# A change to a kernel

A Trainium2 kernel in Tile for eight cores. Each change is traced through the code before it is run; then its result is given, and at the end why.

## The inputs

From the reference program:

~~~python
kernel_name = 'mk_conv_seq_d2_conv_nhwc64_3f072b'
~~~

The reference program's inputs, by name, type and shape, before any split over the cores:

~~~text
x: bfloat16 [2, 256, 64, 64]
L0_conv_w_theta: bfloat16 [128, 256]
L0_conv_b_theta: bfloat16 [128]
L0_conv_w_phi: bfloat16 [128, 256]
L0_conv_b_phi: bfloat16 [128]
L0_conv_w_g: bfloat16 [128, 256]
L0_conv_b_g: bfloat16 [128]
L0_conv_w_out: bfloat16 [256, 128]
L0_conv_b_out: bfloat16 [256]
L1_conv_norm1_g: bfloat16 [256]
L1_conv_norm1_b: bfloat16 [256]
L1_conv_qkv_w: bfloat16 [768, 256]
L1_conv_qkv_b: bfloat16 [768]
L1_conv_rpb_table: bfloat16 [225, 8]
L1_conv_proj_w: bfloat16 [256, 256]
L1_conv_proj_b: bfloat16 [256]
L1_conv_gaze_w: bfloat16 [9, 9, 1, 256]
L1_conv_gaze_b: bfloat16 [256]
L1_conv_norm2_g: bfloat16 [256]
L1_conv_norm2_b: bfloat16 [256]
L1_conv_fc1_w: bfloat16 [1024, 256]
L1_conv_fc1_b: bfloat16 [1024]
L1_conv_fc2_w: bfloat16 [256, 1024]
L1_conv_fc2_b: bfloat16 [256]
~~~

## The kernel

This version passes the check below.

~~~python
import numpy as np
import ml_dtypes
import concourse.bass as bass
from concourse import mybir
from concourse.kernels.custom_comms.mesh import tile_mesh_allgather_device, tile_mesh_alltoall_device
BF = mybir.dt.bfloat16
F32 = mybir.dt.float32
ALU = mybir.AluOpType
AF = mybir.ActivationFunctionType
AX = mybir.AxisListType
GROUPS = [list(range(8))]
UNIT = 904
RATE = 430
SWITCH = 107
LAG = 200
LO, HI = 1e-30, 1e30
def input_shard_spec():
    return {"L1_conv_gaze_w": (None, None, None, ("core_a", "core_b", "hbm"))}
def _perm_tables():
    ident = np.eye(128, dtype=np.float32)
    J = np.zeros((128, 128), np.float32)
    for par in range(2):
        for x in range(64):
            nx, wx = divmod(x, 8)
            J[par * 64 + 63 - (wx * 8 + nx), par * 64 + x] = 1
    return np.stack([ident, J], axis=1).astype(ml_dtypes.bfloat16)
def kernel(tc, ins, outs):
    nc = tc.nc
    with nc.allow_non_contiguous_dma("layout loads"), nc.allow_low_precision("bf16 compute"):
        _Kernel(tc, ins, outs).run()
class _Kernel:
    def __init__(self, tc, ins, outs):
        self.tc, self.nc, self.ins, self.out = tc, tc.nc, ins, outs[0]
    def run(self):
        tc = self.tc
        from contextlib import ExitStack
        with ExitStack() as st:
            P = lambda **k: st.enter_context(tc.tile_pool(**k))
            self.c1 = P(name="c1", bufs=1)
            self.w2 = P(name="w2", bufs=2)
            self.w4 = P(name="w4", bufs=4)
            self.dr = P(name="dr", bufs=1, space=bass.MemoryType.DRAM)
            self.ps = P(name="ps", bufs=2, space=bass.MemoryType.PSUM)
            self.pa = P(name="pa", bufs=1, space=bass.MemoryType.PSUM)
            self.rr = 0
            self.only = None
            self.first = []
            self.tail = False
            self.chains = []
            self.credit = 0.0
            self.now = 0.0
            self.clk = {}
            self.banks = [0.0, 0.0]
            self.used = 0
            self.kv = [[], []]
            self.kvt = [None, None]
            self.a0 = [None, None]
            self.L = [dict(b=0), dict(b=1)]
            PE, ACT, DVE = mybir.EngineType.PE, mybir.EngineType.Activation, mybir.EngineType.DVE
            self.setup_a()
            self.theta(0)
            for _ in self.proj_chunk(0):
                pass
            with tc.manual_schedule(engines={PE, ACT, DVE}):
                self.body()
    def body(self):
        parts = [(0, 0, 4), (0, 4, 2), (0, 6, 2), (1, 0, 4), (1, 4, 2), (1, 6, 2)]
        ev = {k[:2]: dict(done=False, t=0.0) for k in parts}
        pj = self.chain(self.proj_gen())
        sc = self.chain(self.setup_c(), pj)
        po = self.chain(self.proj_own(), pj)
        th = self.chain(self.theta_gen(1), po)
        s00 = self.chain(self.stage1(0, 0, 4), ev[0, 0], sc)
        sd = self.chain(self.setup_d(), sc, th)
        s04 = self.chain(self.stage1(0, 4, 2), ev[0, 4], sc)
        s06 = self.chain(self.stage1(0, 6, 2, send=0), ev[0, 6], sc, s04)
        a0 = self.chain(self.attn(0), s00, s04, s06)
        c0 = self.chain(self.conv(0), s00, s06)
        s10 = self.chain(self.stage1(1, 0, 4), ev[1, 0], s06, pri=1)
        s14 = self.chain(self.stage1(1, 4, 2), ev[1, 4], s10, pri=1)
        p0 = [self.chain(self.proj(0, q), a0, c0, pri=3) for q in range(2)]
        self.first = [s14]
        s16 = self.chain(self.stage1(1, 6, 2, send=0), ev[1, 6], s10, pri=0)
        m0 = [self.chain(self.mlp_h(0, q), ev[1, 6], p0[q], pri=4) for q in range(2)]
        a1 = self.chain(self.attn(1), s16, s14, *m0, pri=2)
        c1 = self.chain(self.conv(1), s16, c0, pri=1)
        for q in range(2):
            self.chain(self.mlp_o(0, q), m0[q], pri=5)
        for q in range(2):
            p = self.chain(self.proj(1, q), a1, c1, pri=0)
            h = self.chain(self.mlp_h(1, q), p, pri=1)
            self.chain(self.mlp_o(1, q), h, pri=2)
        self.stream(parts, ev, {1: [pj], 3: [po, sc, th]})
        self.tail = True
        self.drain()
    def chain(self, gen, *after, pri=0):
        c = dict(gen=gen, after=after, done=False, t=0.0, ready=0.0, last=None, pri=pri, hold=False)
        self.chains.append(c)
        return c
    def able(self, c):
        return all(d["done"] for d in c["after"])
    def start_time(self, c):
        return max([c["ready"]] + [d["t"] for d in c["after"]])
    def advance(self, c, now):
        self.used = 0
        try:
            cost = c["gen"].send(c["last"])
        except StopIteration:
            c["done"] = True
            self.chains.remove(c)
            return 0
        t = now
        tb = None
        for k, v in cost.items():
            if k == "lat":
                t += v
            elif k in ("until", "hold"):
                pass
            elif k == "bg":
                self.clk["pool"] = max(self.clk.get("pool", 0), t) + v
            else:
                if k == "pe" and self.tail:
                    v *= 1.4
                t = max(self.clk.get(k, 0), t) + v
                self.clk[k] = t
                if k != "pe" and tb is None:
                    tb = t
        c["hold"] = cost.get("hold", False)
        for _ in range(self.used):
            self.banks.pop(0)
            self.banks.append(tb or t)
        c["t"] = c["last"] = t
        c["ready"] = cost.get("until", t + LAG)
        return cost.get("pe", 0)
    def step(self, rate):
        self.now += UNIT
        self.credit = min(self.credit + rate, 700.0)
        first = True
        while self.credit > 0:
            for c in self.chains:
                if (self.able(c) and self.start_time(c) <= self.now and self.banks[0] <= self.now + 200
                        and self.clk.get("dve", 0) <= self.now + 1200):
                    break
            else:
                return
            if first:
                self.credit -= SWITCH
            first = False
            self.credit -= self.advance(c, self.now)
    def drain(self, only=None):
        while self.chains:
            cs = [c for c in self.chains if self.able(c) and (only is None or c in only)]
            if not cs:
                break
            t = max(min(self.start_time(c) for c in cs), self.clk.get("pe", 0))
            c = min((c for c in cs if self.start_time(c) <= t), key=lambda c: c["pri"])
            self.advance(c, self.start_time(c))
    def bank(self, dtype=F32):
        if self.only is not None:
            return self.only
        n = 512 if dtype == F32 else 1024
        self.used += 1
        if not self.tail:
            return self.ps.tile([128, n], dtype, tag="ox", name="ox")
        self.rr += 1
        which = self.rr % 3
        if which == 0:
            return self.ps.tile([128, n], dtype, tag="ox", name="ox")
        if which == 1:
            return self.pa.tile([128, n], dtype, tag="acc%d" % (self.rr // 3 % 2), name="oxa")
        return self.ps.tile([128, n], dtype, tag="S", name="oxs")
    def transposes(self, blocks, evac):
        nc = self.nc
        t = self.bank(BF)
        for i, a in enumerate(blocks):
            nc.tensor.transpose(t[:, i * 128:(i + 1) * 128], a, self.ident)
        evac(t[:, :len(blocks) * 128])
    def setup_a(self):
        nc, ins, c1 = self.nc, self.ins, self.c1
        tab = nc.inline_tensor(_perm_tables(), name="permtab")
        pt = c1.tile([128, 2, 128], BF, name="permt")
        nc.scalar.dma_start(out=pt[:], in_=tab[:, :, :])
        self.ident, self.J = pt[:, 0, :], pt[:, 1, :]
        wn = {}
        for nm in ("theta", "phi", "g"):
            wn[nm] = c1.tile([128, 256], BF, name="wn_" + nm)
            nc.scalar.dma_start(out=wn[nm][:], in_=ins["L0_conv_w_" + nm][:, :])
        self.bbc = {}
        for nm in ("theta", "phi"):
            t = c1.tile([128, 128], BF, name="bbc_" + nm)
            nc.scalar.dma_start(out=t[:], in_=ins["L0_conv_b_" + nm][:].partition_broadcast(128))
            self.bbc[nm] = t
        t = c1.tile([128, 1], BF, name="bg")
        nc.scalar.dma_start(out=t[:], in_=ins["L0_conv_b_g"][:].unsqueeze(1))
        self.load_x()
        self.load_w()
        self.setup_b()
        self.mhalf = c1.tile([128, 4], F32, name="mhalf")
        nc.vector.memset(self.mhalf[:], -0.5)
        self.wT = {}
        for nm in ("theta", "phi", "g"):
            wt = c1.tile([128, 2, 128], BF, name="wt_" + nm)
            self.transposes([wn[nm][:, k * 128:(k + 1) * 128] for k in range(2)],
                            lambda p, wt=wt: nc.vector.tensor_copy(wt[:].rearrange("p a b -> p (a b)"), p))
            self.wT[nm] = wt
        self.bg = c1.tile([128, 1], F32, name="bg32")
        nc.vector.tensor_copy(self.bg[:], t[:])
    def load_x(self):
        nc = self.nc
        pid = nc.sync.partition_id()
        xs = self.ins["x"].rearrange("b (k p) h w -> b p k h w", p=128)
        xt = [self.c1.tile([128, 2, 8, 64], BF, name="xo%d" % b) for b in range(2)]
        for k in range(2):
            nc.sync.dma_start(out=xt[0][:, k], in_=xs[0][:, k, bass.ds(pid * 8, 8), :])
        self.xo = [t[:].rearrange("p k h w -> p k (h w)") for t in xt]
        self.xk = []
        xk = self.c1.tile([128, 8, 2, 512], BF, tag="big", name="xk")
        for q in range(8):
            t = xk[:, q]
            nc.sync.dma_start(out=t, in_=xs[0][:, :, q * 8:(q + 1) * 8, :].rearrange("p k h w -> p k (h w)"))
            self.xk.append(t)
        for k in range(2):
            nc.sync.dma_start(out=xt[1][:, k], in_=xs[1][:, k, bass.ds(pid * 8, 8), :])
    def theta(self, b):
        for _ in self.theta_gen(b):
            pass
    def theta_gen(self, b):
        nc = self.nc
        if b == 0:
            self.thT = []
        thT = self.c1.tile([128, 8, 128], BF, name="thT%d" % b)
        self.thT.append(thT)
        xo = self.xo[b]
        for half in range(2):
            p = self.bank()
            for h in range(4):
                for k in range(2):
                    r = half * 4 + h
                    for d in range(2):
                        nc.tensor.matmul(p[d * 64:d * 64 + 64, h * 128:(h + 1) * 128], xo[:, k, r * 64:(r + 1) * 64],
                                         self.wT["theta"][:, k, :], start=(k == 0), stop=(k == 1))
            nc.vector.tensor_tensor(thT[:, half * 4:half * 4 + 4], p[:].rearrange("p (a c) -> p a c", a=4),
                                    self.bbc["theta"][:].unsqueeze(1).to_broadcast([128, 4, 128]), ALU.add)
            yield dict(pe=430, dve=600)
    def keys_values(self, x, ph, g):
        nc = self.nc
        p = self.bank()
        for i in range(4):
            for k in range(2):
                nc.tensor.matmul(p[:, i * 128:(i + 1) * 128], x[:, k, i * 128:(i + 1) * 128],
                                 self.wT["phi"][:, k, :], start=(k == 0), stop=(k == 1))
        nc.vector.tensor_tensor(ph, p[:].rearrange("p (a c) -> p a c", a=4),
                                self.bbc["phi"][:].unsqueeze(1).to_broadcast([128, 4, 128]), ALU.add)
        yield dict(pe=430, dve=600, until=0)
        p = self.bank()
        for k in range(2):
            nc.tensor.matmul(p[:], self.wT["g"][:, k, :], x[:, k, :], start=(k == 0), stop=(k == 1))
        nc.vector.memset(g[:, :, 64:65], 1.0)
        nc.vector.tensor_scalar(g[:, :, 0:64], p[:].rearrange("p (a c) -> p a c", a=8), self.bg[:], None, ALU.add)
        yield dict(pe=430, dve=680, until=0)
    def proj_chunk(self, q):
        if q == 0:
            self.kv0 = self.c1.tile([128, 8, 1032], BF, tag="kv0", name="kv0")
            self.kvt[0] = self.kv0
        kv = self.kv0[:, q]
        ph = kv[:, 0:512].rearrange("p (a c) -> p a c", a=4)
        g = kv[:, 512:1032].rearrange("p (a c) -> p a c", a=8)
        self.kv[0].append((ph, g))
        yield from self.keys_values(self.xk[q], ph, g)
    def proj_gen(self):
        for q in range(1, 8):
            yield from self.proj_chunk(q)
    def proj_own(self):
        own = self.c1.tile([128, 1032], BF, name="kvown")
        yield from self.keys_values(self.xo[1], own[:, 0:512].rearrange("p (a c) -> p a c", a=4),
                                   own[:, 512:1032].rearrange("p (a c) -> p a c", a=8))
        ev = self.c1.tile([128, 8, 1032], BF, tag="big", name="kvall")
        self.kvt[1] = ev
        tile_mesh_allgather_device(self.tc, ev[:], own[:], "R p f -> S p R f", replica_groups=GROUPS)
        for q in range(8):
            self.kv[1].append((ev[:, q, 0:512].rearrange("p (a c) -> p a c", a=4),
                               ev[:, q, 512:1032].rearrange("p (a c) -> p a c", a=8)))
    def stream(self, parts, ev, need):
        nc = self.nc
        units = [(p, u) for p in parts for u in range(32 * p[2] // 4)]
        pend = []
        acc = {}
        def av(p, u, P):
            b, r0, nr = p
            npr = 4 // nr
            if u == 0:
                acc[p] = [self.pa.tile([128, nr, 65], F32, tag="acc%d" % r, name="acc") for r in range(2)]
            for pr in range(npr):
                for j in range(2):
                    h = (u * npr + pr) * 2 + j
                    g = self.kv[b][h // 8][1]
                    for nt in range(nr):
                        for r in range(2):
                            nc.tensor.matmul(acc[p][r][:, nt, :], P[r * 64:(r + 1) * 64, j, (pr * nr + nt) * 128:(pr * nr + nt + 1) * 128],
                                             g[r * 64:(r + 1) * 64, h % 8, :], start=(h == 0 and nt == 0),
                                             stop=(h == 63 and nt == nr - 1), skip_group_check=True)
            if u == 8 * nr - 1:
                self.finish_part(p, acc.pop(p), ev[p[:2]])
        for n, (p, u) in enumerate(units):
            b, r0, nr = p
            npr = 4 // nr
            if u == 0:
                if need.get(parts.index(p)):
                    self.drain(need[parts.index(p)])
                if r0 == 0:
                    self.a0[b] = self.c1.tile([128, 8, 65], F32, name="a0_%d" % b)
                    self.L[b]["oT"] = self.c1.tile([128, 8, 64], BF, name="oT%d" % b)
            S = self.ps.tile([128, 2, 512], F32, tag="S", name="S")
            for pr in range(npr):
                for r in range(2):
                    h = (u * npr + pr) * 2 + r
                    ph = self.kv[b][h // 8][0]
                    nc.tensor.matmul(S[:, r, pr * nr * 128:(pr + 1) * nr * 128], ph[r * 64:(r + 1) * 64, (h % 8) // 2, :],
                                     self.thT[b][r * 64:(r + 1) * 64, r0:r0 + nr].rearrange("p a c -> p (a c)"), start=True, stop=True)
            P = self.w4.tile([128, 2, 512], BF, name="P")
            nc.scalar.activation(P[:].rearrange("p a c -> p (a c)"), S[:].rearrange("p a c -> p (a c)"), AF.Exp)
            pend.append((p, u, P))
            if len(pend) > 2:
                av(*pend.pop(0))
            if not any(q == 8 * o[2] - 1 for o, q, _ in pend[:2]) or n == len(units) - 1:
                self.step(RATE)
            else:
                self.now += UNIT
                self.credit += RATE
        for it in pend:
            av(*it)
    def finish_part(self, p, acc, event):
        nc = self.nc
        b, r0, nr = p
        rs = slice(r0, r0 + nr)
        a0 = self.a0[b]
        nc.vector.tensor_copy(a0[:, rs], acc[0][:])
        nc.vector.tensor_tensor(a0[:, rs], a0[:, rs], acc[1][:], ALU.add)
        self.normalise(b, rs)
        if r0 == 0:
            self.ok = self.c1.tile([128, 2, 8], BF, tag="ok", name="ok")
        nc.vector.tensor_scalar(self.ok[:, 0, rs], a0[:, rs, 64], LO, None, ALU.is_ge)
        nc.vector.tensor_scalar(self.ok[:, 1, rs], a0[:, rs, 64], HI, None, ALU.is_le)
        event["done"] = True
        event["t"] = self.clk["dve"] = max(self.clk.get("dve", 0), self.now) + 1200
    def normalise(self, b, rs):
        nc = self.nc
        rl = self.w2.tile([128, 8, 1], F32, name="rl")
        nc.vector.reciprocal(rl[:, rs], self.a0[b][:, rs, 64:65])
        nc.vector.tensor_tensor(self.L[b]["oT"][:, rs, :], self.a0[b][:, rs, 0:64],
                                rl[:, rs].to_broadcast([128, rs.stop - rs.start, 64]), ALU.mult)
    def count(self):
        nc = self.nc
        t = self.bank()
        nc.tensor.matmul(t[0:1, 0:16], self.onec[:], self.ok[:].rearrange("p a c -> p (a c)"), start=True, stop=True)
        self.flag = self.c1.tile([1, 1], mybir.dt.int32, tag="flag", name="flag")
        cnt = self.w2.tile([1, 1], F32, name="cnt")
        nc.vector.tensor_reduce(cnt[:], t[0:1, 0:16], AX.X, ALU.add)
        nc.vector.tensor_copy(self.flag[:], cnt[:])
    def guard(self, b):
        tc, nc, c1 = self.tc, self.nc, self.c1
        kv = self.kvt[b]
        for c in list(self.chains):
            while c["hold"] and not c["done"]:
                self.advance(c, self.now)
        val = nc.values_load(self.flag[0:1, 0:1], min_val=0, max_val=2048)
        with tc.If(val < 2048):
            w = self.ps.tile([128, 512], F32, tag="ox", name="gw")
            thr = c1.tile([128, 128], BF, tag="gthr", name="thr")
            m = c1.tile([128, 1], F32, tag="gm", name="m")
            mt = c1.tile([128, 1], F32, tag="gmt", name="mt")
            mb = c1.tile([128, 1], BF, tag="gmb", name="mb")
            mr = c1.tile([1, 128], BF, tag="gmr", name="mr")
            s = c1.tile([128, 65], F32, tag="gs65", name="s65")
            P = c1.tile([128, 512], BF, tag="gP", name="gP")
            kc = c1.tile([128, 1032], BF, tag="gkc", name="kc")
            chunk = lambda q: nc.vector.tensor_copy(kc[:], kv[:, bass.ds(q, 1), :].rearrange("p a c -> p (a c)"))
            with tc.For_i(0, 8) as i:
                nc.vector.tensor_copy(thr[:], self.thT[b][:, bass.ds(i, 1), :].rearrange("p a c -> p (a c)"))
                nc.vector.memset(m[:], -3.0e38)
                nc.vector.memset(s[:], 0.0)
                with tc.For_i(0, 8) as q:
                    chunk(q)
                    for r in range(2):
                        h = slice(r * 64, (r + 1) * 64)
                        nc.tensor.matmul(w[:], thr[h, :], kc[h, 0:512], start=True, stop=True)
                        nc.vector.tensor_reduce(mt[:], w[:], AX.X, ALU.max)
                        nc.vector.tensor_tensor(m[:], m[:], mt[:], ALU.max)
                nc.vector.tensor_scalar(mb[:], m[:], -1.0, None, ALU.mult)
                nc.tensor.matmul(w[0:1, 0:128], mb[:], self.ident, start=True, stop=True)
                nc.vector.tensor_copy(mr[:], w[0:1, 0:128])
                with tc.For_i(0, 8) as q:
                    chunk(q)
                    for r in range(2):
                        h = slice(r * 64, (r + 1) * 64)
                        for a in range(4):
                            o = w[:, a * 128:(a + 1) * 128]
                            nc.tensor.matmul(o, kc[h, a * 128:(a + 1) * 128], thr[h, :], start=(a == 0), stop=False, skip_group_check=True)
                            nc.tensor.matmul(o, self.ones[:], mr[:], start=False, stop=True, skip_group_check=True)
                        nc.scalar.activation(P[:], w[:], AF.Exp)
                        for a in range(4):
                            g = 512 + (2 * a + r) * 65
                            nc.tensor.matmul(w[:, 0:65], P[:, a * 128:(a + 1) * 128], kc[:, g:g + 65], start=(a == 0), stop=(a == 3))
                        nc.vector.tensor_tensor(s[:], s[:], w[:, 0:65], ALU.add)
                nc.vector.tensor_copy(self.a0[b][:, bass.ds(i, 1), :].rearrange("p a c -> p (a c)"), s[:])
            self.normalise(b, slice(0, 8))
            self.only = w
            for r0 in (0, 4):
                for _ in self.stage1(b, r0, 4):
                    pass
            self.only = None
    def col(self, name, n):
        t = self.c1.tile([128, n], BF, name="cb_" + name)
        self.nc.sync.dma_start(out=t[:], in_=self.ins[name][:].rearrange("(k p) -> p k", p=128))
        return t
    def bcast(self, name, off, n):
        t = self.c1.tile([128, n], BF, name="bc_" + name)
        self.nc.sync.dma_start(out=t[:], in_=self.ins[name][off:off + n].partition_broadcast(128))
        return t
    def setup_b(self):
        nc, ins, c1 = self.nc, self.ins, self.c1
        dma = nc.sync.dma_start
        self.kbd = [c1.tile([128, 2, 8, 4, 64], BF, name="kbd%d" % b) for b in range(2)]
        self.hmask = c1.tile([128, 4], F32, name="hmask")
        nc.vector.memset(self.hmask[:], 0.0)
        for hh in range(4):
            nc.vector.memset(self.hmask[hh * 32:hh * 32 + 32, hh:hh + 1], 1.0)
        self.kbm = c1.tile([128, 2, 4], F32, name="kbm")
        self.vbd = c1.tile([128, 8, 4, 64], BF, name="vbd")
        nc.gpsimd.memset(self.vbd[:], 0.0)
        self.img = c1.tile([128, 72, 32], BF, name="img")
        nc.gpsimd.memset(self.img[:], 0.0)
        wz = c1.tile([32, 10, 128], BF, name="wz")
        nc.gpsimd.memset(wz[:], 0.0)
        gw = ins["L1_conv_gaze_w"]
        for dy in range(9):
            dma(out=wz[:, dy, 59:68], in_=gw[dy, :, 0, :].rearrange("w c -> c w"))
        wd = self.dr.tile([32, 10, 128], BF, name="wd")
        dma(out=wd[:], in_=wz[:])
        self.TW = c1.tile([128, 160, 64], BF, name="TW")
        wda = wd[:]
        for a in range(2):
            src = bass.AP(wda.tensor, wda.offset + a * 128, [[1, 64], [256, 160], [1, 64]])
            dma(out=self.TW[a * 64:(a + 1) * 64], in_=src)
        tb = c1.tile([8, 225], BF, name="tb")
        dma(out=tb[:], in_=ins["L1_conv_rpb_table"].rearrange("i h -> h i"))
        td = self.dr.tile([8, 225], BF, name="td")
        dma(out=td[:], in_=tb[:])
        bm = c1.tile([128, 8, 64], BF, name="bm")
        tda = td[:]
        te = self.dr.tile([8, 120, 8], BF, name="te")
        dma(out=te[:], in_=bass.AP(tda.tensor, tda.offset, [[1, 8], [15, 120], [1, 8]]))
        tea = te[:]
        for wp in range(2):
            for ny in range(8):
                src = bass.AP(tea.tensor, tea.offset + ny * 8, [[960, 8], [120, 8], [1, 64]])
                dma(out=bm[wp * 64 + ny * 8: wp * 64 + ny * 8 + 8], in_=src)
        self.biasT = c1.tile([128, 8, 64], BF, name="biasT")
        nc.gpsimd.tensor_copy(self.biasT[:], bm[:, :, ::-1])
    def load_w(self):
        nc, ins, c1 = self.nc, self.ins, self.c1
        dma = nc.sync.dma_start
        self.wo = c1.tile([128, 2, 128], BF, tag="hT0", name="wo_n")
        dma(out=self.wo[:], in_=ins["L0_conv_w_out"].rearrange("(k p) c -> p k c", p=128))
        self.qn = c1.tile([128, 6, 256], BF, tag="PT", name="qkv_n")
        dma(out=self.qn[:], in_=ins["L1_conv_qkv_w"].rearrange("(k p) c -> p k c", p=128))
        self.pn = c1.tile([128, 2, 256], BF, tag="x2b0", name="proj_n")
        dma(out=self.pn[:], in_=ins["L1_conv_proj_w"].rearrange("(k p) c -> p k c", p=128))
        self.f1 = c1.tile([128, 8, 256], BF, tag="x1_1", name="fc1_n")
        dma(out=self.f1[:], in_=ins["L1_conv_fc1_w"].rearrange("(k p) c -> p k c", p=128))
        self.f2 = c1.tile([128, 2, 1024], BF, tag="vs1", name="fc2_n")
        dma(out=self.f2[:], in_=ins["L1_conv_fc2_w"].rearrange("(k p) c -> p k c", p=128))
        self.bo = self.bcast("L0_conv_b_out", 0, 256)
        self.pb = c1.tile([1, 256], BF, name="pb")
        dma(out=self.pb[:], in_=ins["L1_conv_proj_b"][:].unsqueeze(0))
        self.onec = c1.tile([128, 1], BF, name="onec")
        nc.vector.memset(self.onec[:], 1.0)
        self.ones = c1.tile([1, 128], BF, name="ones")
        nc.vector.memset(self.ones[:], 1.0)
        self.vb = self.bcast("L1_conv_qkv_b", 512, 256)
        self.cols = {n: self.col(n, k) for n, k in (("L1_conv_norm1_g", 2), ("L1_conv_norm1_b", 2), ("L1_conv_norm2_g", 2),
                                                    ("L1_conv_norm2_b", 2), ("L1_conv_qkv_b", 6), ("L1_conv_gaze_b", 2),
                                                    ("L1_conv_fc1_b", 8), ("L1_conv_fc2_b", 2))}
    def setup_c(self):
        nc, c1 = self.nc, self.c1
        tr = lambda n: dict(pe=54 * n, dve=60 + 65 * n)
        self.woT = c1.tile([128, 256], BF, name="woT")
        self.transposes([self.wo[:, k, :] for k in range(2)], lambda p: nc.vector.tensor_copy(self.woT[:], p))
        yield tr(2)
        self.qkvT = c1.tile([128, 2, 768], BF, name="qkvT")
        for k in range(2):
            self.transposes([self.qn[:, o, k * 128:(k + 1) * 128] for o in range(6)],
                            lambda p, k=k: nc.vector.tensor_copy(self.qkvT[:, k, :], p))
            yield tr(6)
        f = {}
        for n, t in self.cols.items():
            f[n] = c1.tile(list(t.shape), F32, name="cf_" + n)
            nc.vector.tensor_copy(f[n][:], t[:])
        self.g1, self.b1, self.g2, self.b2 = (f["L1_conv_norm%d_%s" % (i, c)] for i in (1, 2) for c in "gb")
        self.qkvb = f["L1_conv_qkv_b"]
        for ch in range(2):
            nc.vector.tensor_scalar(self.kbm[:, ch], self.hmask[:], self.qkvb[:, 2 + ch:3 + ch], None, ALU.mult)
        self.ab = c1.tile([128, 2], F32, name="ab")
        nc.vector.tensor_tensor(self.ab[:], f["L1_conv_gaze_b"][:], self.qkvb[:, 4:6], ALU.add)
        self.f1b, self.f2b = f["L1_conv_fc1_b"], f["L1_conv_fc2_b"]
        yield dict(dve=800)
    def setup_d(self):
        nc, c1 = self.nc, self.c1
        tr = lambda n: dict(pe=54 * n, dve=60 + 65 * n)
        self.projT = c1.tile([128, 2, 256], BF, name="projT")
        self.projTp = c1.tile([128, 2, 256], BF, name="projTp")
        for k in range(2):
            self.transposes([self.pn[:, o, k * 128:(k + 1) * 128] for o in range(2)],
                            lambda p, k=k: nc.vector.tensor_copy(self.projT[:, k, :], p))
            yield tr(2)
            self.transposes([self.pn[:, o, k::2] for o in range(2)],
                            lambda p, k=k: nc.vector.tensor_copy(self.projTp[:, k, :], p))
            yield tr(2)
        self.fc1T = c1.tile([128, 2, 1024], BF, name="fc1T")
        for k in range(2):
            self.transposes([self.f1[:, o, k * 128:(k + 1) * 128] for o in range(8)],
                            lambda p, k=k: nc.vector.tensor_copy(self.fc1T[:, k, :], p))
            yield tr(8)
        self.fc2T = c1.tile([128, 8, 256], BF, name="fc2T")
        for o in range(2):
            self.transposes([self.f2[:, o, k * 128:(k + 1) * 128] for k in range(8)],
                            lambda p, o=o: nc.vector.tensor_copy(self.fc2T[:, :, o * 128:(o + 1) * 128],
                                                                 p.rearrange("p (k c) -> p k c", k=8)))
            yield tr(8)
    def rstd(self, mv, n):
        nc = self.nc
        rs = self.w4.tile([128, 2], F32, name="rs")
        ve = self.w4.tile([128, 2], F32, name="ve")
        nc.vector.tensor_scalar(ve[:, 0:n], mv[:, 0:n, 1], 1e-5, None, ALU.add)
        nc.gpsimd.tensor_tensor(rs[:, 0:n], ve[:, 0:n], self.mhalf[:, 0:n], ALU.pow)
        return rs
    def ln_stats(self, xin):
        nc = self.nc
        n = xin.shape[1]
        st = self.w4.tile([128, 2, 6], F32, name="st")
        mv = self.w4.tile([128, 2, 2], F32, name="mv")
        for t in range(n):
            nc.vector.bn_stats(st[:, t, :], xin[:, t, :])
        for t in range(n):
            nc.vector.bn_aggr(mv[:, t, :], st[:, t, :])
        return mv, self.rstd(mv, n)
    def ln_apply(self, xin, mv, rs):
        nc = self.nc
        n = xin.shape[1]
        xn = self.w4.tile([128, 2, 256], BF, name="xn")
        for t in range(n):
            nc.vector.tensor_scalar(xn[:, t, :], xin[:, t, :], mv[:, t, 0:1], rs[:, t:t + 1], ALU.subtract, ALU.mult)
        return xn
    def channels_psum(self, xn, n):
        nc = self.nc
        p = self.bank(BF)
        for k in range(2):
            for t in range(n):
                o, i = p[:, (k * n + t) * 128:(k * n + t + 1) * 128], xn[:, t, k * 128:(k + 1) * 128]
                if self.only is None:
                    nc.tensor.transpose(o, i, self.ident)
                else:
                    nc.tensor.matmul(o, i, self.ident, start=True, stop=True)
        return p
    def l1_alloc(self, b):
        c1, L = self.c1, self.L[b]
        L["x1"] = c1.tile([128, 4, 256], F32, tag="x1_%d" % b, name="x1")
        L["xT"] = c1.tile([128, 2, 8, 64], BF, name="xT_%d" % b)
        L["xW"] = c1.tile([128, 2, 8, 8, 8], BF, name="xW_%d" % b)
        L["qT"] = c1.tile([128, 2, 8, 8, 8], BF, name="qT_%d" % b)
        L["vs"] = [(0, c1.tile([128, 8, 8, 32], BF, tag="vs%d" % b, name="vs"))]
        L["vr"] = {}
    def stage1(self, b, r0, nr, send=None):
        nc, L = self.nc, self.L[b]
        if "xT" not in L:
            self.l1_alloc(b)
        xo, oT, xT, xW, qT = self.xo[b], L["oT"][:].rearrange("p a c -> p (a c)"), L["xT"], L["xW"], L["qT"]
        t0, n = r0 // 2, nr // 2
        rows = slice(r0, r0 + nr)
        p = self.bank()
        for i in range(n):
            sl = slice((t0 + i) * 128, (t0 + i + 1) * 128)
            nc.tensor.matmul(p[:, i * 256:(i + 1) * 256], oT[:, sl], self.woT[:], start=True, stop=False, skip_group_check=True)
            for k in range(2):
                nc.tensor.matmul(p[:, i * 256 + k * 128:i * 256 + (k + 1) * 128], xo[:, k, sl], self.ident,
                                 start=False, stop=(k == 1), skip_group_check=True)
        x1 = L["x1"][:, t0:t0 + n]
        nc.vector.tensor_tensor(x1, p[:, 0:n * 256].rearrange("p (a c) -> p a c", a=n),
                                self.bo[:].unsqueeze(1).to_broadcast([128, n, 256]), ALU.add)
        mv, rs = self.ln_stats(x1)
        if send is not None and self.only is None:
            self.count()
        yield dict(pe=214 * n, dve=170 + 640 * n, pool=500)
        xn = self.ln_apply(x1, mv, rs)
        yield dict(dve=330 * n)
        p = self.channels_psum(xn, n)
        for k in range(2):
            nc.vector.tensor_scalar(xT[:, k, rows].rearrange("p r (w n) -> p r n w", w=8),
                                    p[:, k * n * 128:(k + 1) * n * 128].rearrange("p (r n w) -> p r n w", r=nr, n=8),
                                    self.g1[:, k:k + 1], self.b1[:, k:k + 1], ALU.mult, ALU.add)
        yield dict(pe=108 * n, dve=120 + 270 * n)
        for rp in range(r0, r0 + nr, 2):
            p = self.bank()
            for i in range(2):
                for k in range(2):
                    for d in range(2):
                        nc.tensor.matmul(p[d * 64:d * 64 + 64, i * 256:(i + 1) * 256], xT[:, k, rp + i, :],
                                         self.qkvT[:, k, 512:768], start=(k == 0), stop=(k == 1))
            off, vs = [v for v in L["vs"] if v[0] <= rp][-1]
            nc.vector.tensor_tensor(vs[:, :, rp - off:rp - off + 2, :].rearrange("p j r c -> p r j c"),
                                    p[:].rearrange("p (r j c) -> p r j c", r=2, j=8),
                                    self.vb[:].rearrange("p (j c) -> p j c", j=8).unsqueeze(1).to_broadcast([128, 2, 8, 32]), ALU.add)
            if rp == r0:
                for k in range(2):
                    nc.gpsimd.tensor_copy(xW[:, k, :, rows, :].rearrange("p n r w -> p r w n"),
                                          xT[:, k, rows].rearrange("p r (w n) -> p r w n", w=8))
            yield dict(pe=430, dve=600, bg=1130 * n if rp == r0 else 0, until=0)
        if send is not None:
            for c in list(self.chains):
                if b == 1 and c in self.first:
                    while not c["done"]:
                        self.advance(c, self.start_time(c))
            self.guard(b)
            self.exchange_v(b, 0)
        c = nr * 64
        for ch in range(2):
            p = self.bank()
            for k in range(2):
                nc.tensor.matmul(p[:, 0:c], self.qkvT[:, k, 256 + ch * 128:256 + (ch + 1) * 128], xT[:, k, rows].rearrange("p r x -> p (r x)"),
                                 start=(k == 0), stop=(k == 1))
            pv = p[:, 0:c].rearrange("p (r w n) -> p r w n", r=nr, w=8)
            kb = self.kbd[b][:, ch].rearrange("p n h (r w) -> p h r w n", r=8)
            for hh in range(4):
                if self.tail and hh % 2:
                    nc.scalar.activation(kb[:, hh, rows], pv, AF.Identity, scale=self.hmask[:, hh:hh + 1], bias=self.kbm[:, ch, hh:hh + 1])
                else:
                    nc.vector.tensor_scalar(kb[:, hh, rows], pv, self.qkvb[:, 2 + ch:3 + ch], self.hmask[:, hh:hh + 1], ALU.add, ALU.mult)
            yield dict(pe=c, dve=240 + 4 * c if not self.tail else 120 + 2 * c, until=0)
            p = self.bank()
            for k in range(2):
                nc.tensor.matmul(p[:, 0:c], self.qkvT[:, k, ch * 128:(ch + 1) * 128], xT[:, k, rows].rearrange("p r x -> p (r x)"),
                                 start=(k == 0), stop=(k == 1))
            nc.vector.tensor_scalar(qT[:, ch, :, rows, :].rearrange("p n r w -> p r w n"),
                                    p[:, 0:c].rearrange("p (r w n) -> p r w n", r=nr, w=8),
                                    self.qkvb[:, ch:ch + 1], 4.0, ALU.add, ALU.mult)
            yield dict(pe=c, dve=60 + c, until=0)
    def exchange_v(self, b, i):
        L = self.L[b]
        off, vs = L["vs"][i]
        nr = vs.shape[2]
        vr = self.c1.tile([128, 8, nr * 32], BF, tag="vr%d" % i, name="vr")
        tile_mesh_alltoall_device(self.tc, vr[:], vs[:].rearrange("p j r c -> p j (r c)"), replica_groups=GROUPS, stream="v")
        L["vr"][i] = (off, nr, vr)
    def image(self, b, i):
        nc = self.nc
        off, nr, vr = self.L[b]["vr"][i]
        v = vr[:].rearrange("p y (r c) -> p r y c", r=nr)
        f0 = 4 + off * 8
        for h in range(2):
            o = self.img[h * 64:h * 64 + 64, f0 - h:f0 - h + nr * 8, :].rearrange("p (r y) c -> p r y c", r=nr)
            if not self.tail:
                nc.vector.tensor_copy(o, v[h * 64:h * 64 + 64])
            elif h == 0:
                nc.scalar.activation(o, v[0:64], AF.Identity)
            else:
                nc.gpsimd.tensor_copy(o, v[64:128])
    def conv(self, b):
        nc, c1, L = self.nc, self.c1, self.L[b]
        gs = c1.tile([128, 8, 16, 8], BF, name="gs")
        yield dict(lat=1500 if self.tail else 3500)
        for i in range(len(L["vs"])):
            self.image(b, i)
        yield dict(act=1800, lat=400) if self.tail else dict(dve=1200)
        for q in range(2):
            p = self.bank()
            for cp in range(8):
                for d in range(5):
                    for par in range(2):
                        c = (q * 8 + cp) * 2 + par
                        nc.tensor.matmul(p[par * 64:par * 64 + 64, cp * 64:(cp + 1) * 64], self.TW[:, c * 5 + d, :],
                                         self.img[:, 2 * d:2 * d + 64, c], start=(d == 0), stop=(d == 4), skip_group_check=True)
                if cp in (1, 3, 5):
                    yield dict(pe=540, until=0, hold=True)
            nc.vector.tensor_copy(gs[:, :, q * 8:q * 8 + 8, :].rearrange("p y c r -> p c r y"),
                                  p[:].rearrange("p (c r y) -> p c r y", c=8, r=8))
            yield dict(pe=540, dve=600)
        gr = c1.tile([128, 8, 128], BF, name="gr")
        tile_mesh_alltoall_device(self.tc, gr[:], gs[:].rearrange("p y c r -> p y (c r)"), replica_groups=GROUPS, stream="g")
        yield dict(lat=3500)
        gzT = c1.tile([128, 2, 8, 64], BF, name="gzT")
        L["gzT"] = gzT
        grv = gr[:].rearrange("p j (c r) -> p r (j c)", r=8)
        p = self.bank(BF)
        for r in range(8):
            nc.tensor.transpose(p[:, r * 128:(r + 1) * 128], grv[:, r, :], self.J)
        nc.vector.tensor_copy(gzT[:].rearrange("p a r x -> p r a x"), p[:].rearrange("p (r a x) -> p r a x", r=8, a=2))
        yield dict(pe=432, dve=1100)
    def attn_v(self, b, wp):
        nc, xW = self.nc, self.L[b]["xW"]
        p = self.bank()
        for i in range(2):
            w = wp * 2 + i
            for k in range(2):
                for d in range(2):
                    nc.tensor.matmul(p[d * 64:d * 64 + 64, i * 256:(i + 1) * 256], xW[:, k, w].rearrange("p r x -> p (r x)"),
                                     self.qkvT[:, k, 512:768], start=(k == 0), stop=(k == 1))
        for par in range(2):
            s = slice(par * 64, par * 64 + 64)
            o = self.vbd[s, wp * 2:wp * 2 + 2, :, par * 32:par * 32 + 32]
            i = p[s].rearrange("p (w h a d) -> p w h a d", w=2, h=4, a=2)[:, :, :, par, :]
            if self.tail:
                nc.scalar.activation(o, i, AF.Identity)
            else:
                nc.vector.tensor_copy(o, i)
    def attn_s(self, b, wp):
        nc, qT = self.nc, self.L[b]["qT"][:].rearrange("p c n r w -> p c (n r w)")
        p = self.bank()
        nc.tensor.matmul(p[:], self.ident, self.biasT[:].rearrange("p h m -> p (h m)"), start=True, stop=False, skip_group_check=True)
        for i in range(2):
            w = wp * 2 + i
            for ch in range(2):
                nc.tensor.matmul(p[i * 64:(i + 1) * 64, ch * 256:(ch + 1) * 256], qT[:, ch, w * 64:(w + 1) * 64],
                                 self.kbd[b][:, ch, w].rearrange("p h m -> p (h m)"), start=False, stop=True, skip_group_check=True)
        p3 = p[:].rearrange("p (h m) -> p h m", h=8)
        mx = self.w4.tile([128, 8, 1], F32, name="mx")
        nc.vector.tensor_reduce(mx[:], p3, AX.X, ALU.max)
        sb = self.w2.tile([128, 8, 64], F32, name="sb")
        nc.vector.tensor_tensor(sb[:], p3, mx[:].to_broadcast([128, 8, 64]), ALU.subtract)
        return sb
    def attn_e(self, sb):
        nc = self.nc
        pe = self.w2.tile([128, 8, 64], BF, name="pe")
        self.last_exp = nc.scalar.activation(pe[:], sb[:], AF.Exp)
        return pe
    def attn_n(self, pe):
        nc = self.nc
        l = self.w4.tile([128, 8, 1], F32, name="l")
        nc.vector.tensor_reduce(l[:], pe[:], AX.X, ALU.add)
        rl = self.w4.tile([128, 8, 1], F32, name="rlw")
        nc.vector.reciprocal(rl[:], l[:])
        pn = self.w4.tile([128, 8, 64], BF, name="pn")
        nc.gpsimd.tensor_tensor(pn[:], pe[:], rl[:].to_broadcast([128, 8, 64]), ALU.mult)
        return pn
    def attn_t(self, PT, pns, wp):
        nc = self.nc
        pt = self.bank(BF)
        for j in range(2):
            for hp in range(4):
                o = j * 512 + hp * 128
                nc.tensor.transpose(pt[:, o:o + 128], pns[wp + j][:, hp * 2:hp * 2 + 2, :].rearrange("p h m -> p (h m)"), self.ident)
        o = PT[:, wp:wp + 2].rearrange("p a h n -> p (a h n)")
        if self.tail:
            nc.scalar.activation(o, pt[:], AF.Identity)
        else:
            nc.vector.tensor_copy(o, pt[:])
    def attn(self, b):
        nc, c1, L = self.nc, self.c1, self.L[b]
        PT = c1.tile([128, 4, 4, 128], BF, name="PT")
        sb, pe, pn, ts, te, tn = {}, {}, {}, {}, {}, {}
        for i in range(6):
            if i < 4:
                sb[i] = self.attn_s(b, i)
                ts[i] = yield dict(pe=430, dve=1200, until=ts.get(i - 1, 0))
            if 0 <= i - 1 < 4:
                pe[i - 1] = self.attn_e(sb[i - 1])
                te[i - 1] = yield dict(act=480, until=0)
            if i < 4:
                self.attn_v(b, i)
                yield dict(pe=430, **{"act" if self.tail else "dve": 800}, until=te.get(i - 2, 0))
            else:
                yield dict(until=te[i - 2])
            if 0 <= i - 2 < 4:
                pn[i - 2] = self.attn_n(pe[i - 2])
                tn[i - 2] = yield dict(dve=700, pool=1100, until=tn.get(1, 0) if i == 4 else ts.get(i, 0))
            if i == 4:
                self.attn_t(PT, pn, 0)
                yield dict(pe=432, **{"act" if self.tail else "dve": 1100}, until=te[3])
        yield dict(until=tn[3])
        self.attn_t(PT, pn, 2)
        yield dict(pe=432, **{"act" if self.tail else "dve": 1100})
        aT = c1.tile([128, 2, 512], BF, name="aT")
        L["aT"] = aT
        for ch in range(2):
            p = self.bank()
            for w in range(8):
                for e in range(2):
                    hp = ch * 2 + e
                    o = p[e * 64:e * 64 + 64, :].rearrange("p (y n x) -> p n y x", y=8, n=8)[:, w]
                    nc.tensor.matmul(o, self.vbd[:, w, hp, :], PT[:, w // 2, hp, (w % 2) * 64:(w % 2) * 64 + 64],
                                     start=(w == 0), stop=(w == 7), skip_group_check=True)
            if self.tail:
                nc.scalar.activation(aT[:, ch, :], p[:], AF.Identity, bias=self.ab[:, ch:ch + 1])
            else:
                nc.vector.tensor_scalar(aT[:, ch, :], p[:], self.ab[:, ch:ch + 1], None, ALU.add)
            yield dict(pe=216, **{"act" if self.tail else "dve": 600}, until=0)
        yield {}
    def proj(self, b, tp):
        nc, L = self.nc, self.L[b]
        if "hT" not in L:
            L["hT"] = self.c1.tile([128, 2, 512], BF, name="hT%d" % b)
            L["x2b"] = self.c1.tile([128, 4, 256], BF, name="x2b%d" % b)
        hT, x2b = L["hT"], L["x2b"]
        p = self.bank()
        for i in range(2):
            t = tp * 2 + i
            o = p[:, i * 256:(i + 1) * 256]
            for k in range(2):
                nc.tensor.matmul(o, L["aT"][:, k, t * 128:(t + 1) * 128], self.projT[:, k, :], start=(k == 0), stop=False)
            nc.tensor.matmul(o, self.ones[:], self.pb[:], start=False, stop=False)
            for k in range(2):
                nc.tensor.matmul(o, L["gzT"][:, k, 2 * t:2 * t + 2, :].rearrange("p r x -> p (r x)"), self.projTp[:, k, :], start=False, stop=(k == 1))
            if i == 0:
                yield dict(pe=535, until=0, hold=True)
        x2 = self.w2.tile([128, 2, 256], F32, name="x2")
        nc.vector.tensor_tensor(x2[:], p[:].rearrange("p (a c) -> p a c", a=2), L["x1"][:, tp * 2:tp * 2 + 2, :], ALU.add)
        mv, rs = self.ln_stats(x2[:])
        nc.gpsimd.tensor_copy(x2b[:, tp * 2:tp * 2 + 2], x2[:])
        yield dict(pe=535, dve=1450, pool=600)
        hn = self.ln_apply(x2[:], mv, rs)
        yield dict(dve=660)
        p = self.channels_psum(hn, 2)
        for k in range(2):
            nc.vector.tensor_scalar(hT[:, k, tp * 256:(tp + 1) * 256], p[:, k * 256:(k + 1) * 256], self.g2[:, k:k + 1], self.b2[:, k:k + 1],
                                    ALU.mult, ALU.add)
        yield dict(pe=216, dve=660)
    def mlp_h(self, b, tp):
        nc, c1, L = self.nc, self.c1, self.L[b]
        sl = slice(tp * 256, (tp + 1) * 256)
        if not hasattr(self, "G"):
            self.G = c1.tile([128, 2, 2, 8, 256], BF, tag="kv0", name="G")
        G = self.G[:, b, tp]
        for o in range(0, 8, 2):
            p = self.bank()
            for e in range(2):
                for k in range(2):
                    nc.tensor.matmul(p[:, e * 256:(e + 1) * 256], self.fc1T[:, k, (o + e) * 128:(o + e + 1) * 128], L["hT"][:, k, sl],
                                     start=(k == 0), stop=(k == 1))
            for e in range(2):
                nc.scalar.activation(G[:, o + e, :], p[:, e * 256:(e + 1) * 256], AF.Gelu, bias=self.f1b[:, o + e:o + e + 1])
            yield dict(pe=430, act=720, until=0)
    def mlp_o(self, b, tp):
        nc, c1, L = self.nc, self.c1, self.L[b]
        G = self.G[:, b, tp]
        y = c1.tile([128, 2, 256], BF, tag="y%d" % tp, name="y")
        for ch in range(2):
            p = self.bank()
            for t in range(2):
                nc.tensor.matmul(p[:, t * 128:(t + 1) * 128], L["x2b"][:, tp * 2 + t, ch * 128:(ch + 1) * 128], self.ident,
                                 start=(t == 0), stop=False, skip_group_check=True)
            for o in range(8):
                nc.tensor.matmul(p[:, 0:256], self.fc2T[:, o, ch * 128:(ch + 1) * 128], G[:, o, :],
                                 start=False, stop=(o == 7), skip_group_check=True)
                if o == 3:
                    yield dict(pe=535, until=0, hold=True)
            nc.vector.tensor_scalar(y[:, ch, :], p[:, 0:256], self.f2b[:, ch:ch + 1], None, ALU.add)
            yield dict(pe=430, dve=340, until=0)
        if "ev" not in L:
            L["ev"] = c1.tile([128, 2, 8, 512], BF, tag="big", name="ev")
        ev = L["ev"][:, tp]
        tile_mesh_allgather_device(self.tc, ev, y[:].rearrange("p a b -> p (a b)"), "R p f -> S p R f", replica_groups=GROUPS, stream="y")
        for ch in range(2):
            dst = self.out[b, ch * 128:(ch + 1) * 128].rearrange("c (r t h) w -> c t r (h w)", t=2, h=4)[:, tp]
            nc.sync.dma_start(out=dst, in_=ev[:, :, ch * 256:(ch + 1) * 256])
~~~

## The check

Each version is built for the chip and then run in the instruction-level simulator with its race detector on. The run must end, and the outputs must be finite and agree with the reference within bounds. A version can fail by a data race, a semaphore race, a deadlock, NaN or inf, wrong values, a read of memory that it has not written, or a refusal by the build. The simulator fills memory that was never written with NaN and refuses most reads of bytes that still belong to an earlier tile. Tile gives a tile its slot at its first write; tiles of one tag take their slots in the order in which the code first writes them, while other ready work may be reordered; a deadlock over slots is found when the kernel is built. The race detector takes semaphore waits and drains, with what follows from them, as order. Queue order serves between TensorE's matmuls and transposes, except in the row-tile case below; on another engine it does not order a compute instruction's write after an earlier compute instruction's read, whatever the distance. It also counts as data races, when nothing orders them, two engines on one PSUM bank and 32-partition quadrant, reads included; two matmuls from different row tiles of one tiling mode into one bank and quadrant; and two Pool instructions in which different Q7 cores both read or both write the same 16 partitions, the cores being counted from each operand's start partition. A wait on an engine's compute instruction covers its earlier compute instructions. Most reads of SBUF or PSUM bytes last written under another tensor's name are refused, padding included.

## Change 1, to the kernel above

~~~diff
--- before.py
+++ after.py
@@ -81,8 +81,9 @@
         p0 = [self.chain(self.proj(0, q), a0, c0, pri=3) for q in range(2)]
         self.first = [s14]
         s16 = self.chain(self.stage1(1, 6, 2, send=0), ev[1, 6], s10, pri=0)
-        m0 = [self.chain(self.mlp_h(0, q), ev[1, 6], p0[q], pri=4) for q in range(2)]
-        a1 = self.chain(self.attn(1), s16, s14, *m0, pri=2)
+        self.exps = dict(done=False, t=0.0)
+        a1 = self.chain(self.attn(1), s16, s14, pri=2)
+        m0 = [self.chain(self.mlp_h(0, q), self.exps, p0[q], pri=4) for q in range(2)]
         c1 = self.chain(self.conv(1), s16, c0, pri=1)
         for q in range(2):
             self.chain(self.mlp_o(0, q), m0[q], pri=5)
@@ -764,6 +765,8 @@
             if 0 <= i - 1 < 4:
                 pe[i - 1] = self.attn_e(sb[i - 1])
                 te[i - 1] = yield dict(act=480, until=0)
+                if b == 1 and i == 4:
+                    self.exps.update(done=True, t=te[3])
             if i < 4:
                 self.attn_v(b, i)
                 yield dict(pe=430, **{"act" if self.tail else "dve": 800}, until=te.get(i - 2, 0))
~~~

### Trace

1. Hunks.
 - Hunk 1: creates the plain dict `self.exps`. `a1` loses `*m0` from its `after` list and moves ahead of `m0` in list order. `m0` waits on `self.exps` instead of `ev[1, 6]`. Tags reached include `PT`, `aT`, `vbd`, `kv0`, `big`, `y0`, `y1` and the rotating PSUM banks.
 - Hunk 2: in `attn(1)`, after the yield that follows `attn_e` at i=4, `exps` becomes done with t=te[3].

2. Can the chains stall in Python? At i=4, `0 <= i - 1 < 4` holds and te[3] is assigned by the yield before `update` reads it. `able` needs "done" and `start_time` needs "t"; both keys exist. `a1` no longer needs `m0`, so there is no cycle.

3. Does `attn(1)` overtake users of `PT`, `vbd` or `aT` from batch 0? The order a0, p0, m0, a1 is gone. `a0` and `p0` become able in the second half of the stream. PE work there is about 1264+4736+4752+2528+1264+2572 = 17116, against roughly 60 steps at 430-107 = 323, about 19400. So p0 plausibly ends before the tail, and any rest has the latencies of `s16` to run in. This is only an estimate; no failure is established.

4. `G` (tag `kv0`): its first write is in `mlp_h(0)`, after every batch 0 `av` and `guard(0)` in program order. That one closes.

5. New question: does `mlp_o(0, q)` (pri 5) still finish before `mlp_o(1, q)` (pri 2)? Both use `tag="y%d" % tp` in a pool with `bufs=1`. Formerly `m0` ended before `a1` began, leaving all of attn(1) for `mlp_o(0)`. The clocks of `drain` can be run by hand, with 0 = end of `s16`, PE costs times 1.4 and p0 finished.

6. First part.
 - `a1` runs attn_s(0), attn_v(0), attn_s(1) to PE 1806. `c1` issues its image (ready 4404).
 - attn_s(3) ends on PE at 4812. `c1` (pri 1, `until=0`) takes PE to 7836.
 - attn_v(3) ends at 8438. attn_e(3) gives te[3] near 9718, and `exps` is set.
 - `c1` takes PE from 8636 to 11660. attn_t follows to 12265.

7. Middle.
 - `m0[0]` runs four yields of 602 from 12265, with `c1`'s `lat=3500` (ready 16160) and attn_t(2) between, and ends on PE at 15278 (act 17345).
 - `m0[1]` runs two yields to 16482. `c1` transposes to 17087 (dve 18187). The two aT yields of `a1` reach 17691. `m0[1]` ends at 18895 (act 21425).
 - `proj(1, 0)` and `proj(1, 1)` (pri 0) take PE to 21891, ready again at 22643 and 24141.

8. Last part.
 - `mlp_o(0, 0)` runs its four yields from 21891 to 24593 in the gaps, then gathers y0.
 - proj(1,0) takes PE to 24895. `mlp_o(0, 1)` runs its first channel: 25644 (held bank), then 26246, where `y[:, 0, :]` of the batch 0 y1 is written.
 - proj(1,0) is done (t 25593), so `mlp_h(1, 0)` (pri 1) starts. proj(1,1) interleaves, then `mlp_h(1, 1)` follows to about 31364.
 - `mlp_o(1, 0)` (start 29913, pri 2) runs all four yields to 34066. Then `mlp_o(1, 1)` (start 32793, pri 2) runs. `mlp_o(0, 1)`, at pri 5, gets nothing in between, since every one of these yields has `until=0`.

9. Consequence. `mlp_o(1, 1)` puts `nc.vector.tensor_scalar(y[:, ch, :], ...)` into the batch 1 y1 while the batch 0 y1 has only channel 0. The single slot is released only after the batch 0 gather, which needs the channel 1 write. DVE lies under `tc.manual_schedule(engines={PE, ACT, DVE})`, so that write stands later in DVE order than the write waiting for the slot. Each waits for the other.

10. Does the held bank fail sooner? `mlp_o(0, 1)` was past its hold when preempted, so it holds no bank. Had it stopped at `o == 3` on an `acc0` or `acc1` bank (`bufs=1`), eight `mlp_h(1)` bank requests would come round to its slot (the rotation repeats after six) and lock in the same way. Stopped before its first yield or after its last, it would be harmless.

11. Does `ev` (tag `big`) lock on its own? The gather is outside the three manual engines, so a batch 1 gather may wait while the batch 0 one proceeds. No separate lock follows.

12. Weighing. The only fault found is the circular slot wait on `y1`, or on a PSUM bank for a nearby phase. It rests on hand-run clock estimates; a shift of about 1.3 microseconds either way could avoid it. No unordered access or unwritten read was found. The forecast is a slot deadlock found when the kernel is built.

Verdict before the run: it deadlocks (chance of passing: 32 in 100).

### Result

The version deadlocked.

~~~text
concourse.bass_interp.DeadlockException: Deadlock detected!
Tile ev_5360 (needed by I-5362, InstRemoteDMABroadcastHostgenTriggerAnt from custom_comms/mesh.py::135) is waiting for a slot of tag 'big' of pool 'c1' (bufs=1); all of that tag's slots are held by ev_5249.
Tile y_5369 (needed by I-5381, InstTensorScalarPtr from kernel.py::858) is waiting for a slot of tag 'y1' of pool 'c1' (bufs=1); all of that tag's slots are held by y_5259.
If the tiles on a line above must be live at the same time, raise bufs= for their tag or give some of them another tag.
Core 0, ins I-5365, InstRemoteDMABroadcastHostgenTriggerAnt from custom_comms/mesh.py::144 deadlocked waiting for instruction I-5362, InstRemoteDMABroadcastHostgenTriggerAnt from custom_comms/mesh.py::135 to complete in instruction I-5365
Core 0, ins I-5366, InstRemoteWaitInc from custom_comms/mesh.py::156 deadlocked waiting for instruction I-5365, InstRemoteDMABroadcastHostgenTriggerAnt from custom_comms/mesh.py::144 to complete in instruction I-5366
Core 0, ins I-5366, InstRemoteWaitInc from custom_comms/mesh.py::156 deadlocked waiting for instruction I-5362, InstRemoteDMABroadcastHostgenTriggerAnt from custom_comms/mesh.py::135 to start in instruction I-5366
Core 0, ins I-5367, InstDMACopy from kernel.py::866 deadlocked waiting for instruction I-5366, InstRemoteWaitInc from custom_comms/mesh.py::156 to complete in instruction I-5367
Core 0, ins I-5368, InstDMACopy from kernel.py::866 deadlocked waiting for instruction I-5366, InstRemoteWaitInc from custom_comms/mesh.py::156 to complete in instruction I-5368
Core 0, ins I-5393, InstTensorScalarPtr from kernel.py::858 deadlocked waiting for instruction I-5381, InstTensorScalarPtr from kernel.py::858 to start in instruction I-5393
Core 0, ins I-5395, InstRemoteDMABroadcastHostgenTriggerAnt from custom_comms/mesh.py::135 deadlocked waiting for instruction I-5366, InstRemoteWaitInc from custom_comms/mesh.py::156 to start in instruction I-5395
[cut]
~~~

## Trying a fix

Step 9 found it: y_5369 is batch 1's `y1`, y_5259 batch 0's half-written one. The ev_5360 line adds that `mlp_o(1, 0)` also took `big` before the remaining batch 0 gather into ev_5249. Both `mlp_o(1, q)` must follow both `mlp_o(0, q)`; `attn(1)` likewise lost its order after `p0`.

~~~diff
--- before.py
+++ after.py
@@ -83,13 +83,12 @@
         s16 = self.chain(self.stage1(1, 6, 2, send=0), ev[1, 6], s10, pri=0)
         self.exps = dict(done=False, t=0.0)
-        a1 = self.chain(self.attn(1), s16, s14, pri=2)
+        a1 = self.chain(self.attn(1), s16, s14, *p0, pri=2)
         m0 = [self.chain(self.mlp_h(0, q), self.exps, p0[q], pri=4) for q in range(2)]
         c1 = self.chain(self.conv(1), s16, c0, pri=1)
-        for q in range(2):
-            self.chain(self.mlp_o(0, q), m0[q], pri=5)
+        o0 = [self.chain(self.mlp_o(0, q), m0[q], pri=5) for q in range(2)]
         for q in range(2):
             p = self.chain(self.proj(1, q), a1, c1, pri=0)
             h = self.chain(self.mlp_h(1, q), p, pri=1)
-            self.chain(self.mlp_o(1, q), h, pri=2)
+            self.chain(self.mlp_o(1, q), h, *o0, pri=2)
         self.stream(parts, ev, {1: [pj], 3: [po, sc, th]})
         self.tail = True
~~~

All batch 0 writes of `y` and uses of `ev` now precede batch 1's, so neither single slot can close a circle, and the new edges form no cycle among the chains. `*p0` restores the order over `PT` and `aT`. The remaining risk is a PSUM bank held by `mlp_o(0, 1)` while others make six requests; the failed run listed no bank wait, and at most five requests seem to remain from a late gap. Chance of passing: 85 in 100.

The patched version passed the check.

The run bears out the edges to `mlp_o(1, q)`; it was not made on a chip. The patch cures the fault and keeps the later `m0`, giving up the interleaving of the two output stages. "also took `big`" is false: ev_5360 "is waiting for a slot". Left unordered: `conv(1)` rewrites the single `gzT` that `proj(0, q)` reads, and `mlp_h(1, q)` has no `*o0`.

## Why change 1 failed

The rule comes from `bufs=1` and `manual_schedule`: on a hand-ordered engine, the next batch's first write to a single slot has to be emitted after all the work on that engine that the earlier batch's last use of the slot needs. For `ev`, which the gathers write and not a hand-ordered engine, the earlier uses are the gathers and output copies of both `mlp_o(0, q)`, and these need the DVE writes of both `y` tiles. Before the change no direct edge protected these lines; `*m0` before `a1` gave `mlp_o(0, q)` all of `attn(1)` to finish.

On a chip. The build stops while the instructions are being ordered, so no program exists and nothing reaches a chip.

The trace in hindsight. The forecast was right, and step 9 decided it: the `y1` wait is in the message, and the emission order recounted in steps 7 and 8 leads to it.

- Step 11, "No separate lock follows", is likely false. The wait for `big` could follow from the `y1` cycle alone, but the message also has I-5395, a later gather trigger, waiting for I-5366 to start. Batch 0's second gather, emitted later still, would likely be held in the same way. The step assumed how gathers are ordered in code not printed.
- Step 10: "Stopped before its first yield" being "harmless" is likely false: batch 0's `ev` would still lack its second gather, so batch 1's gathers would wait for `big` and keep `y1` held, and batch 0's own `y1` would wait for that (not run). "After its last" is likely false too, since the gather stands after the last yield and would be emitted behind batch 1's.
- Step 12: "a shift of about 1.3 microseconds either way" fails likewise; only a shift that finishes `mlp_o(0, 1)` first is sure to help.

Step 10's held-bank case is not excluded by an edge in the patched version, since `mlp_h(1, q)` has no `*o0`; that run did not meet it.

To carry over. When a change delays one batch's chain under a priority-driven emission order, check every `bufs=1` tag it shares with the next batch, including the gather destination that two chains fill, for an edge, direct or through other chains, that puts the earlier batch's uses of the tag first.
